# A change to a kernel

A Trainium2 kernel in raw Bass for eight cores. Each change is traced through the code before it is run; then its result is given, and at the end why.

## The inputs

From the reference program:

~~~python
kernel_name = 'mk_prb_d1_jaxref_1024_2c8306'
def setup_inputs(seed: int = 0):
    np.random.seed(seed)
    _w = jnp.asarray
    def _L0_attn_setup():
        import jax, jax.numpy as jnp
        import numpy as np
        B, T, E = (2, 2048, 1024)
        H, DH = (16, 64)
        DKV = 256
        DR = 32
        def _rope(x):
            d = x.shape[-1]
            t = x.shape[-2]
            half = d // 2
            inv = 1.0 / 10000.0 ** (jnp.arange(half, dtype=jnp.float32) / half)
            ang = jnp.arange(t, dtype=jnp.float32)[:, None] * inv[None, :]
            cos, sin = (jnp.cos(ang), jnp.sin(ang))
            x1, x2 = (x[..., :half], x[..., half:])
            return jnp.concatenate([x1 * cos - x2 * sin, x2 * cos + x1 * sin], axis=-1)
        key = jax.random.key(seed)
        ks = jax.random.split(key, 9)
        s = 0.02
        return {'x': jax.random.normal(ks[0], (B, T, E), dtype=jnp.float32), 'Wq': jax.random.normal(ks[1], (E, H * DH), dtype=jnp.float32) * s, 'Wqr': jax.random.normal(ks[2], (E, H * DR), dtype=jnp.float32) * s, 'Wkr': jax.random.normal(ks[3], (E, DR), dtype=jnp.float32) * s, 'Wkvd': jax.random.normal(ks[4], (E, DKV), dtype=jnp.float32) * s, 'Wku': jax.random.normal(ks[5], (DKV, H * DH), dtype=jnp.float32) * s, 'Wvu': jax.random.normal(ks[6], (DKV, H * DH), dtype=jnp.float32) * s, 'Wo': jax.random.normal(ks[7], (E, E), dtype=jnp.float32) * s, 'lobo_log': jnp.zeros((H,), dtype=jnp.float32)}
    _L0_attn_in = _L0_attn_setup()
    def _L0_ffn_setup():
        import jax, jax.numpy as jnp
        import numpy as np
        MANT_BITS = 8
        _PWL_X = jnp.linspace(-4.0, 4.0, 33, dtype=jnp.float32)
        _PWL_Y = 0.5 * _PWL_X * (1.0 + jax.lax.erf(_PWL_X / jnp.sqrt(jnp.float32(2.0))))
        def float2fix(x, mantissa_bits):
            s = jnp.float32(2.0 ** mantissa_bits)
            q = jnp.round(x * s) / s
            return x + jax.lax.stop_gradient(q - x)
        def pwlin_gelu_basic(x, mantissa_bits_in, mantissa_bits_out):
            xq = float2fix(x, mantissa_bits_in)
            y = jnp.interp(xq, _PWL_X, _PWL_Y)
            y = jnp.where(xq > 4.0, xq, jnp.where(xq < -4.0, jnp.float32(0.0), y))
            return float2fix(y, mantissa_bits_out)
        key = jax.random.key(seed)
        k_x, k_w1, k_b1, k_w2, k_b2 = jax.random.split(key, 5)
        dim, ff_dim = (1024, 4096)
        B, S = (32, 512)
        sc1 = 1.0 / np.sqrt(dim)
        sc2 = 1.0 / np.sqrt(ff_dim)
        return {'x': jax.random.normal(k_x, (B, S, dim), dtype=jnp.float32), 'w1': jax.random.uniform(k_w1, (dim, ff_dim), jnp.float32, -sc1, sc1), 'b1': jax.random.uniform(k_b1, (ff_dim,), jnp.float32, -sc1, sc1), 'w2': jax.random.uniform(k_w2, (ff_dim, dim), jnp.float32, -sc2, sc2), 'b2': jax.random.uniform(k_b2, (dim,), jnp.float32, -sc2, sc2)}
    _L0_ffn_in = _L0_ffn_setup()
    _d = {
        "L0_attn_x": _L0_attn_in["x"],
        "L0_attn_Wq": _L0_attn_in["Wq"],
        "L0_attn_Wqr": _L0_attn_in["Wqr"],
        "L0_attn_Wkr": _L0_attn_in["Wkr"],
        "L0_attn_Wkvd": _L0_attn_in["Wkvd"],
        "L0_attn_Wku": _L0_attn_in["Wku"],
        "L0_attn_Wvu": _L0_attn_in["Wvu"],
        "L0_attn_Wo": _L0_attn_in["Wo"],
        "L0_attn_lobo_log": _L0_attn_in["lobo_log"],
        "L0_ffn_w1": _L0_ffn_in["w1"],
        "L0_ffn_b1": _L0_ffn_in["b1"],
        "L0_ffn_w2": _L0_ffn_in["w2"],
        "L0_ffn_b2": _L0_ffn_in["b2"],
    }
    _x0 = _d["L0_attn_x"]
    _d["L0_attn_x"] = jax.random.normal(jax.random.fold_in(jax.random.key(seed), 1), (4, 4096, 1024), dtype=_x0.dtype)
    del _x0
    return _d
~~~

## The kernel

This version passes the check below. Parts that the changes do not touch are left out, as marked.

~~~python
import numpy as np
import ml_dtypes
from contextlib import ExitStack
import concourse.bass as bass
import concourse.mybir as mybir
from concourse.bass_utils import run_bass_kernel_spmd
F32 = mybir.dt.float32
BF16 = mybir.dt.bfloat16
AF = mybir.ActivationFunctionType
ALU = mybir.AluOpType
AX = mybir.AxisListType
B, T, E = 4, 4096, 1024
H = 16
FF = 4096
SCALE96 = float(np.float32(1.0) / np.sqrt(np.float32(96.0), dtype=np.float32))
NEG_BIG = -1.0e20
LN_EPS = 1e-5
ROUND = 49152.0
SEG = 3145728.0
UNITS = 40
PERIODS = 16
def host_tables(half):
# ... lines 23 to 31 left out
    cq = np.ascontiguousarray(np.tile(cos[tok_q].T, (8, 1)))
    sq = np.ascontiguousarray(np.tile(sin[tok_q].T, (8, 1)))
# ... lines 34 to 94 left out
def unit(u):
    for qb in range(4):
        if u < 4 * qb + 4:
            return qb, u, 512 - 128 * max(0, u - 4 * qb)
        u -= 4 * qb + 4
def build_program(nc):
    def din(name, shape):
        return nc.dram_tensor(name, shape, F32, kind="ExternalInput").ap()
    xbd, xtd = din("xb", [T, E]), din("xt", [E, 2048])
# ... lines 104 to 110 left out
    outd = nc.dram_tensor("out", [E, 2048], F32, kind="ExternalOutput").ap()
    w1bf = nc.dram_tensor("w1bf", [FF, E], BF16, kind="Internal").ap()
    w2bf = nc.dram_tensor("w2bf", [FF, E], BF16, kind="Internal").ap()
    wobf = nc.dram_tensor("wobf", [E, E], BF16, kind="Internal").ap()
    rsd = nc.dram_tensor("rsd", [T, 512], F32, kind="Internal").ap()
    keep = ExitStack()
    def sem(name):
        return keep.enter_context(nc.semaphore(name))
    s_bar, s_cst, s_wat = sem("bar"), sem("cst"), sem("wat")
    s_xin = [sem(f"xin{i}") for i in range(4)]
    s_tr = [sem(f"tr{i}") for i in range(4)]
    s_tabq = [sem(f"tabq{i}") for i in range(2)]
    s_tabk = [sem(f"tabk{i}") for i in range(2)]
    s_ln, s_vh, s_pmm, s_pa, s_pd = sem("ln"), sem("vh"), sem("pmm"), sem("pa"), sem("pd")
    s_var, s_std, s_wqt, s_wkt = sem("var"), sem("std"), sem("wqt"), sem("wkt")
    s_ini, s_qh, s_mrow = sem("ini"), [sem("qh0"), sem("qh1")], sem("mrow")
    s_st, s_ex, s_pv, s_yf = sem("st"), sem("ex"), sem("pv"), sem("yf")
    s_rp, s_mx, s_kev, s_mxf, s_tm, s_m3 = (sem("rp"), sem("mx"), sem("kev"),
                                            sem("mxf"), sem("tm"), sem("m3"))
    s_ytr, s_wf, s_row, s_vr = sem("ytr"), sem("wf"), sem("row"), sem("vr")
    s_w1 = [sem(f"w1l{i}") for i in range(4)]
    s_w2 = [sem(f"w2l{i}") for i in range(4)]
    s_wo, s_xt, s_rl = sem("wol"), [sem("xt0"), sem("xt1")], [sem("rl0"), sem("rl1")]
    s_rs, s_os = [sem("rs0"), sem("rs1")], [sem("os0"), sem("os1")]
    s_hmm, s_f, s_g, s_hq = sem("hmm"), sem("fev"), sem("gel"), sem("hq")
    s_v1, s_v2, s_v3, s_v4, s_v5, s_v6 = (sem(f"v{i}") for i in range(1, 7))
    s_out, s_oev, s_oa = sem("outm"), sem("oev"), sem("oa")
    def sb(stack, name, shape, dt):
        return stack.enter_context(nc.sbuf_tensor(name, shape, dt))
    XNQ = sb(keep, "xnTq", [128, 8, 2048], BF16)
    QC = sb(keep, "qc", [128, 8, 2048], BF16)
    c_tile = sb(keep, "c_tile", [128, H], F32)
    b1t, b2t = sb(keep, "b1t", [128, 32], F32), sb(keep, "b2t", [128, 8], F32)
    gb = sb(keep, "biases", [128, 3], F32)
    idn = sb(keep, "idn_sb", [128, 128], F32)
    idb = sb(keep, "idn_bf", [128, 128], BF16)
    tri = sb(keep, "tri_sb", [128, 2, 128], BF16)
    PS = keep.enter_context(nc.psum_tensor("ps", [128, 4096], F32))
    with ExitStack() as pa:
        latent = sb(pa, "latent", [128, 2, T], BF16)
        QR = sb(pa, "qr", [128, 2, 2, 2048], BF16)
        KR = sb(pa, "kr", [128, T], BF16)
        wku = sb(pa, "wku_sb", [128, 2, E], BF16)
        wvu = sb(pa, "wvu_sb", [128, 2, E], BF16)
        with ExitStack() as p:
# ... lines 156 to 159 left out
            SLAB = sb(p, "slab", [128, 2, 8, 256], BF16)
            WKVD = sb(p, "wkvd_sb", [128, 8, 256], BF16)
            WKR = sb(p, "wkr_sb", [128, 8, 64], BF16)
            WQ = sb(p, "wq_sb", [128, 8, 1024], BF16)
            WQR = sb(p, "wqr_sb", [128, 8, 512], BF16)
            CQ, SQ = sb(p, "cq_sb", [128, 2, 512], F32), sb(p, "sq_sb", [128, 2, 512], F32)
            CSK = sb(p, "csk_sb", [64, 2, 512], F32)
            RT = sb(p, "ropetmp", [128, 4, 512], F32)
        with ExitStack() as a:
            KA = sb(a, "ka", [128, 4, T], BF16)
            VA = sb(a, "va", [128, 2, 32, 130], BF16)
            QH = sb(a, "qh", [128, 3, 2048], BF16)
            ET = sb(a, "et", [128, 4, 2, 512], BF16)
            YT = sb(a, "ytok", [128, 2, 16, 128], BF16)
            MX = sb(a, "mx", [128, 16, 8], F32)
            MF = sb(a, "mf", [128, 2, 16], F32)
            M3 = sb(a, "m3", [16, 2, 3, 128], BF16)
            MR = sb(a, "mr", [16, 128], F32)
            RY = sb(a, "ry", [128, 2, 4, 2], F32)
    with ExitStack() as f:
        HQ0 = sb(f, "hq0", [128, 32, 512], BF16)
        WO = sb(f, "wo_sb", [128, 8, 1024], BF16)
        W1C = sb(f, "w1c", [128, 4, 8, 128], BF16)
        W2C = sb(f, "w2c", [128, 4, 8, 128], BF16)
        T1 = sb(f, "t1", [128, 3, 1024], F32)
        T2 = sb(f, "t2", [128, 2, 1024], F32)
        G0 = sb(f, "g0", [128, 2, 1024], F32)
        G1 = sb(f, "g1", [128, 2, 1024], F32)
        XT = sb(f, "xts", [128, 2, 512], F32)
        RL = sb(f, "rl", [128, 2, 512], F32)
        OT = sb(f, "ot", [128, 512], F32)
        OS = sb(f, "os", [128, 2, 512], F32)
    HQ = [HQ0[:], QC[:].rearrange("p a b -> p (a b)").rearrange("p (c t) -> p c t", t=512)]
    PSTEPS = projection_steps()
    PEND = {k: max(c for kind, _, _, c in PSTEPS if kind in k)
            for k in (("lat", "q"), ("kr", "qa", "qb"))}
    RING = ring_steps()
    def pbank(n):
        return PS[:, (n % 8) * 512:(n % 8) * 512 + 512]
    YB = PS[:, 0:260].rearrange("p (t c) -> p t c", c=65)
    def scores(U):
        lo = 512 + (U % 2) * 1024
        return PS[:, lo:lo + 1024].rearrange("p (k c) -> p k c", c=512)
    def ring_bank(slot):
        return PS[:, 2560:3584] if slot == 0 else PS[:, 3584:4096]
    def ring_upto(h, u):
        n = len(RING[h][1])
        done = sum(2 * unit(i)[2] for i in range(u + 1))
        return min(n, -(-n * done * 100 // (34816 * 86)))
    def ring_read(e, h, i):
        for back in (2,):
# ... lines 211 to 219 left out
            else:
                kind, count = RING[hh][1][j][0], RING[hh][1][j][7]
                e.wait_ge(s_mx if kind == "max" else s_kev, count)
    def tr_step(h):
        first, steps = RING[h]
        slot = (first + len(steps)) % 2
        return ring_bank(slot)[0:16, 0:128]
    def stage_end(e, stage):
        e.sem_inc(s_bar, 1)
        e.wait_ge(s_bar, 5 * stage)
    def kv_done(pair):
        return 16 * (pair + 1)
    def sp_program(e):
        def load_x(t):
            e.dma_start(out=xtile[:, t % 4, :], in_=xbd[t * 128:(t + 1) * 128, :]
                        ).then_inc(s_xin[t % 4], 16)
# ... lines 236 to 256 left out
        def load_q(h):
            d = QH[:, h % 3, :]
            r = (h % 8) * 16
            e.dma_start(out=d[0:64, :], in_=QC[(h % 2) * 64:(h % 2) * 64 + 64, h // 2, :]
                        ).then_inc(s_qh[h % 2], 16)
            for part in range(2):
                e.dma_start(out=d[64 + 16 * part:80 + 16 * part, :],
                            in_=QR[r:r + 16, part, h // 8, :]).then_inc(s_qh[h % 2], 16)
        def load_max(h):
            e.wait_ge(s_m3, h + 1)
            for i in range(3):
                e.dma_start(
                    out=QH[112 + i:113 + i, h % 3, :].rearrange("p (t c) -> p t c", c=128),
                    in_=M3[0:16, h % 2, i, :]).then_inc(s_mrow, 16)
# ... lines 271 to 283 left out
                e.dma_start(out=QC[:, pair, :].rearrange("p (k c) -> p k c", c=128),
                            in_=YT[:, pair % 2, :, :], transpose=True).then_inc(s_ytr, 16)
        e.wait_ge(s_ytr, 128)
        for i in range(2):
            e.wait_ge(s_qh[i], 384)
        e.wait_ge(s_mrow, 768)
        stage_end(e, 2)
        e.wait_ge(s_wf, 288)
        def load_w1(tg, fc):
            n = tg * 32 + fc
            if n >= 4:
                e.wait_ge(s_hmm, n - 3)
            e.dma_start(out=W1C[:, n % 4, :, :].rearrange("p a b -> p (a b)"),
                        in_=w1bf[fc * 128:(fc + 1) * 128, :]).then_inc(s_w1[n % 4], 16)
        def load_w2(tg, j):
            n = tg * 32 + j
            if n >= 4:
                m = n - 4
                e.wait_ge(s_oa, m + 1)
            e.dma_start(out=W2C[:, n % 4, :, :].rearrange("p a b -> p (a b)"),
                        in_=w2bf[j * 128:(j + 1) * 128, :]).then_inc(s_w2[n % 4], 16)
        def load_xt(n):
            blk, ft = n // 8, n % 8
            if n >= 2:
                e.wait_ge(s_oev, n - 1)
            e.dma_start(out=XT[:, n % 2, :], in_=xtd[ft * 128:(ft + 1) * 128,
                                                     blk * 512:(blk + 1) * 512]
                        ).then_inc(s_xt[n % 2], 16)
        def load_rs(n):
            if n == 0:
                for i in range(2):
                    e.wait_ge(s_rs[i], 256)
            if n >= 2:
                e.wait_ge(s_oev, 32 + n - 1)
            e.dma_start(out=RL[:, n % 2, :], in_=rsd[n * 128:(n + 1) * 128, :]
                        ).then_inc(s_rl[n % 2], 16)
        load_w1(0, 0)
        for d in range(8):
            e.dma_start(out=WO[:, d, :], in_=wobf[d * 128:(d + 1) * 128, :]
                        ).then_inc(s_wo, 16)
        load_w1(0, 1)
        load_xt(0)
        load_w1(0, 2)
        load_xt(1)
        for j in range(32):
            if j + 3 < 32:
                load_w1(0, j + 3)
            if j + 2 < 32:
                load_xt(j + 2)
        for tg in range(1, 5):
            for j in range(32):
                if tg < 4:
                    load_w1(tg, j)
                load_w2(tg - 1, j)
                if j % 4 == 1:
                    load_rs((tg - 1) * 8 + j // 4)
    def pool_program(e):
        def load_w(dst, src, n, landed):
            e.dma_start(out=dst[:, 0:n, :], in_=src.rearrange("(k p) c -> p k c", p=128)
                        ).then_inc(landed, 16)
        def load_csk(s):
            if s >= 2:
                e.wait_ge(s_pd, next(q[3] for q in PSTEPS if q[0] == "kr" and q[1] == s - 2))
            e.dma_start(out=CSK[:, s % 2, :], in_=cskd[:, s * 512:(s + 1) * 512]
                        ).then_inc(s_tabk[s % 2], 16)
        def load_cs(b):
            if b >= 2:
                e.wait_ge(s_pd, max(q[3] for q in PSTEPS if q[0] == "qa" and q[1] == b - 2))
            for dst, src in ((CQ, cqd), (SQ, sqd)):
                e.dma_start(out=dst[:, b % 2, :], in_=src[:, b * 512:(b + 1) * 512]
                            ).then_inc(s_tabq[b % 2], 16)
# ... lines 355 to 363 left out
        for s in range(8):
            if s == 0:
# ... lines 366 to 369 left out
                for dst, src in ((idb[:], idnd), (idn[:], idnd),
                                 (tri[:].rearrange("p a b -> p (a b)"), trid),
                                 (c_tile[:], lobod), (b1t[:], b1d), (b2t[:], b2d)):
                    e.dma_start(out=dst, in_=src).then_inc(s_cst, 16)
            if s + 2 < 8:
                load_csk(s + 2)
# ... lines 376 to 379 left out
        e.wait_ge(s_wqt, 32)
        e.wait_ge(s_cst, 96)
        for i in range(2):
            e.wait_ge(s_tabk[i], 64)
            e.wait_ge(s_tabq[i], 64)
        stage_end(e, 1)
        e.dma_start(out=ET[96:112, :, :, :].rearrange("p a b c -> p (a b c)")[:, 0:2048],
                    in_=tileqd).then_inc(s_row, 16)
        for hh in range(2):
            e.memset(VA[:, :, :, 65 * hh + 64:65 * hh + 65], 1.0).then_inc(s_ini, 1)
        casts = [(w1bf, w1d, i) for i in range(8)] + [(w2bf, w2d, i) for i in range(8)] \
            + [(wobf, wod, i) for i in range(2)]
        for i, (to, of, j) in enumerate(casts):
            e.wait_ge(s_ex, 32 * i + 8)
            e.dma_start(out=to[j * 512:(j + 1) * 512, :],
                        in_=of[j * 512:(j + 1) * 512, :]).then_inc(s_wf, 16)
        e.wait_ge(s_wf, 288)
        stage_end(e, 2)
        for n in range(32):
            e.wait_ge(s_oev, n + 1)
            blk, ft = n // 8, n % 8
            r = (blk * 8 + ft) * 128
            e.dma_start(out=rsd[r:r + 128, :], in_=OS[:, n % 2, :]).then_inc(s_rs[n % 2], 16)
        for n in range(32):
            blk, ft = n // 8, n % 8
            e.wait_ge(s_oev, 32 + n + 1)
            e.dma_start(out=outd[ft * 128:(ft + 1) * 128, blk * 512:(blk + 1) * 512],
                        in_=OS[:, n % 2, :]).then_inc(s_os[n % 2], 16)
        for i in range(2):
            e.wait_ge(s_os[i], 256)
    def pe_program(e):
        for n, (kind, s, part, _) in enumerate(PSTEPS):
            if n >= 8:
                k8, c8 = PSTEPS[n - 8][0], PSTEPS[n - 8][3]
                e.wait_ge(s_pa if k8 in ("lat", "q") else s_pd, c8)
            if n == 0:
                e.wait_ge(s_wat, 32)
            if kind == "q" and s == 0 and part == 0:
                e.wait_ge(s_wqt, 32)
            if kind == "lat" and part == 0:
                for i in range(4):
                    e.wait_ge(s_tr[i], 16 * (s + 1))
            bank = pbank(n)
            if kind in ("lat", "kr"):
                m = 128 if kind == "lat" else 64
                bv = bank[0:m, :].rearrange("p (i o c) -> p i o c", i=2, o=2)
                for o in range(2):
# ... lines 427 to 434 left out
            else:
                for dc in range(8):
# ... lines 437 to 441 left out
                    ins = e.matmul(bank, wt, XNQ[:, dc, s * 512:(s + 1) * 512],
                                   start=(dc == 0), stop=(dc == 7))
            ins.then_inc(s_pmm, 1)
        e.wait_ge(s_pmm, len(PSTEPS))
        stage_end(e, 1)
        def ring(h, i):
            kind, idx, slot, oi, at, w, _, _ = RING[h][1][i]
            bank = ring_bank(slot)
            ring_read(e, h, i)
            if kind == "max":
                hd = h + 1
                if oi == 0 and at == 0:
                    e.wait_ge(s_qh[hd % 2], 48 * (hd // 2 + 1))
                    e.wait_ge(s_kev, kv_done(hd // 2))
                last = at + w == 256 * (oi + 1)
                for m in range(0, w, 512):
                    wd = min(512, w - m)
                    masked = last and m + wd == w
                    ins = e.matmul(bank[:, m:m + wd],
                                   QH[0:112, hd % 3, oi * 128:(oi + 1) * 128],
                                   KA[0:112, hd % 4, at + m:at + m + wd],
                                   start=True, stop=not masked)
                    if masked:
                        ins = e.matmul(bank[:, m + wd - 256:m + wd - 128], idb[:], tri[:, 0, :],
                                       start=False, stop=True)
            else:
                pair = h // 2 + 1 if h >= 0 else 0
                if idx == 0 and h >= 1:
                    e.wait_ge(s_st, UNITS * h)
                if idx < 8:
                    for lc in range(2):
                        ins = e.matmul(bank[:, 0:512],
                                       wku[:, lc, pair * 128:(pair + 1) * 128],
                                       latent[:, lc, idx * 512:(idx + 1) * 512],
                                       start=(lc == 0), stop=(lc == 1))
                else:
                    for k in range(4):
                        kc = 4 * (idx - 8) + k
                        for lc in range(2):
                            ins = e.matmul(bank[:, k * 128:(k + 1) * 128],
                                           latent[:, lc, kc * 128:(kc + 1) * 128],
                                           wvu[:, lc, pair * 128:(pair + 1) * 128],
                                           start=(lc == 0), stop=(lc == 1))
            ins.then_inc(s_rp, 1)
        def transpose_max(h):
            ring_read(e, h, len(RING[h][1]))
            e.wait_ge(s_mxf, h + 2)
            e.transpose(tr_step(h), MF[:, (h + 1) % 2, :], idn[:]).then_inc(s_tm, 1)
        def weighted(U):
# ... lines 491 to 499 left out
            for k in range(2):
                for t in range(t0, 4):
                    ins = e.matmul(YB[:, t, :], ET[:, U % 4, k, (t - t0) * 128:(t - t0 + 1) * 128],
# ... lines 503 to 505 left out
                                   skip_group_check=True)
            ins.then_inc(s_pv, 1)
        e.wait_ge(s_ini, 9)
        for i in range(len(RING[-1][1])):
            ring(-1, i)
        transpose_max(-1)
        for U in range(UNITS * H):
# ... lines 513 to 519 left out
            for k in range(2):
# ... lines 521 to 525 left out
                if k == 0 and g >= 4 * qb:
                    ins = e.matmul(scores(U)[:, 0, 0:128], idb[:], tri[:, 1, :],
                                   start=False, stop=True)
            ins.then_inc(s_st, 1)
            for i in range(ring_upto(h, u - 1) if u else 0, ring_upto(h, u)):
                ring(h, i)
            if u == 37 and h < H - 1:
                transpose_max(h)
            if U >= 2:
# ... lines 535 to 537 left out
        e.wait_ge(s_pv, UNITS * H)
        stage_end(e, 2)
        def out_bank(n):
            return PS[:, 2048 + (n % 4) * 512:2048 + (n % 4) * 512 + 512]
        def hidden(tg, fc):
            n = tg * 32 + fc
            if n >= 4:
                e.wait_ge(s_f, n - 3)
            e.wait_ge(s_w1[n % 4], 16 * (n // 4 + 1))
            for dc in range(8):
                ins = e.matmul(PS[:, (n % 4) * 512:(n % 4) * 512 + 512], W1C[:, n % 4, dc, :],
                               XNQ[:, dc, tg * 512:(tg + 1) * 512],
                               start=(dc == 0), stop=(dc == 7))
            ins.then_inc(s_hmm, 1)
        def heads_out(n):
            blk, ft = n // 8, n % 8
            if n >= 4:
                e.wait_ge(s_oev, n - 3)
            if n == 0:
                e.wait_ge(s_wo, 128)
            for d in range(8):
                ins = e.matmul(out_bank(n), WO[:, d, ft * 128:(ft + 1) * 128],
                               QC[:, d, blk * 512:(blk + 1) * 512],
                               start=(d == 0), stop=(d == 7))
            ins.then_inc(s_out, 1)
        def second(tg, j):
            ft, g = j // 4, j % 4
            n = 32 + 8 * tg + ft
            m = tg * 32 + j
            if g == 0:
                e.wait_ge(s_oev, n - 3)
            e.wait_ge(s_w2[m % 4], 16 * (m // 4 + 1))
            if ft == 0:
                e.wait_ge(s_hq, tg * 16 + 4 * g + 4)
            for k in range(8):
                ins = e.matmul(out_bank(n), W2C[:, m % 4, k, :], HQ[tg % 2][:, 8 * g + k, :],
                               start=(g == 0 and k == 0), stop=(g == 3 and k == 7))
            ins.then_inc(s_oa, 1)
        for j in range(32):
            hidden(0, j)
            heads_out(j)
        for tg in range(1, 4):
            for j in range(32):
                hidden(tg, j)
                second(tg - 1, j)
        for j in range(32):
            second(3, j)
    def act_program(e):
        def std(t):
            e.wait_ge(s_var, t + 1)
            e.activation(mv[:, t % 4, 2:3], mv[:, t % 4, 1:2], AF.Sqrt, bias=gb[:, 2:3]
                         ).then_inc(s_std, 1)
        for t in range(5):
            std(t)
        for n, (kind, s, part, _) in enumerate(PSTEPS):
            if kind == "lat":
                if part == 0:
                    for t in range(4 * s + 5, min(4 * s + 9, 32)):
                        std(t)
                e.wait_ge(s_pmm, n + 1)
                e.activation(latent[:, part, s * 512:(s + 1) * 512], pbank(n), AF.Copy
                             ).then_inc(s_pa, 1)
            elif kind == "q":
                e.wait_ge(s_pmm, n + 1)
                e.activation(QC[:, part, s * 512:(s + 1) * 512], pbank(n), AF.Copy
                             ).then_inc(s_pa, 1)
        e.wait_ge(s_pa, PEND["lat", "q"])
        stage_end(e, 1)
        e.wait_ge(s_cst, 96)
        e.activation(c_tile[:], c_tile[:], AF.Exp).then_inc(s_ini, 1)
        steps_seen = 0
        def ring(h, i):
            nonlocal steps_seen
            steps_seen += 1
            kind, idx, slot = RING[h][1][i][:3]
            if kind != "kv":
                return
            bank = ring_bank(slot)
            pair = h // 2 + 1 if h >= 0 else 0
            e.wait_ge(s_rp, steps_seen)
            if idx < 8:
                for hh in range(2):
                    ins = e.activation(KA[0:64, (2 * pair + hh) % 4, idx * 512:(idx + 1) * 512],
                                       bank[64 * hh:64 * hh + 64, 0:512], AF.Copy)
            else:
                kc = 4 * (idx - 8)
                dst = VA[:, pair % 2, kc:kc + 4, :].rearrange("p k (h c) -> p k h c", c=65)
                ins = e.activation(dst[:, :, :, 0:64],
                                   bank[:, 0:512].rearrange("p (k h c) -> p k h c", k=4, h=2),
                                   AF.Copy)
            ins.then_inc(s_kev, 1)
        for i in range(len(RING[-1][1])):
            ring(-1, i)
        for U in range(UNITS * H):
# ... lines 632 to 636 left out
            e.activation(ET[:, U % 4, :, 0:w], scores(U)[:, :, 0:w], AF.Exp, scale=SCALE96
                         ).then_inc(s_ex, 1)
            for i in range(ring_upto(h, u - 1) if u else 0, ring_upto(h, u)):
                ring(h, i)
        e.wait_ge(s_ex, UNITS * H)
        stage_end(e, 2)
        def gelu(k):
            e.wait_ge(s_v2, k + 1)
            if k >= 2:
                e.wait_ge(s_hq, k - 1)
            e.activation(G0[:, k % 2, :], T2[:, k % 2, :], AF.Gelu, bias=gb[:, 0:1])
            e.activation(G1[:, k % 2, :], T2[:, k % 2, :], AF.Gelu, bias=gb[:, 1:2]
                         ).then_inc(s_g, 1)
        for k in range(64):
            tg, fp = k // 16, k % 16
            if k >= 3:
                e.wait_ge(s_v5, k - 2)
            for i in range(2):
                n = tg * 32 + 2 * fp + i
                e.wait_ge(s_hmm, n + 1)
                e.activation(T1[:, k % 3, 512 * i:512 * i + 512],
                             PS[:, (n % 4) * 512:(n % 4) * 512 + 512], AF.Identity,
                             bias=b1t[:, 2 * fp + i:2 * fp + i + 1]).then_inc(s_f, 1)
            if k >= 1:
                gelu(k - 1)
        gelu(63)
    def dve_program(e):
        done = 0
        def after(ins):
            nonlocal done
            done += 1
            ins.then_inc(s_vh, 1)
            e.wait_ge(s_vh, done)
        def ln_stats(t):
            b = t % 2
            x = xtile[:, t % 4, :]
            e.wait_ge(s_xin[t % 4], 16 * (t // 4 + 1))
            if t >= 2:
                e.wait_ge(s_var, t - 1)
            e.bn_stats(st[:, b, 0, :], x[:, 0:512])
            after(e.bn_stats(st[:, b, 1, :], x[:, 512:1024]))
            if t >= 4:
                e.wait_ge(s_ln, t - 3)
            e.bn_aggr(mv[:, t % 4, 0:2], st[:, b, :, :]).then_inc(s_var, 1)
        def ln_scale(t):
            e.wait_ge(s_std, t + 1)
            after(e.reciprocal(mv[:, t % 4, 3:4], mv[:, t % 4, 2:3]))
            if t >= 4:
                e.wait_ge(s_tr[t % 4], 16 * (t // 4))
            e.tensor_scalar(xnt[:, t % 4, :], xtile[:, t % 4, :], mv[:, t % 4, 0:1],
                            mv[:, t % 4, 3:4], ALU.subtract, ALU.mult).then_inc(s_ln, 1)
        def rope_k(n, s):
            bank = pbank(n)
            e.wait_ge(s_pmm, n + 1)
            if s >= 1:
                e.wait_ge(s_pd, PSTEPS[n][3] - 1)
            e.wait_ge(s_tabk[s % 2], 16 * (s // 2 + 1))
            e.tensor_tensor(RT[0:32, 0, :], bank[0:32, :], CSK[0:32, s % 2, :], ALU.mult)
            after(e.tensor_tensor(RT[0:32, 1, :], bank[32:64, :], CSK[32:64, s % 2, :],
                                  ALU.mult))
            e.tensor_tensor(KR[64:96, s * 512:(s + 1) * 512], RT[0:32, 0, :],
                            RT[0:32, 1, :], ALU.add).then_inc(s_pd, 1)
        def rope_q(n, b, g):
            lo, hi = pbank(n), pbank(n + 1)
# ... lines 701 to 703 left out
            e.wait_ge(s_tabq[b % 2], 32 * (b // 2 + 1))
            e.tensor_tensor(RT[:, 0, :], lo, c, ALU.mult)
            e.tensor_tensor(RT[:, 1, :], hi, s_, ALU.mult)
            e.tensor_tensor(RT[:, 2, :], hi, c, ALU.mult)
            after(e.tensor_tensor(RT[:, 3, :], lo, s_, ALU.mult))
            e.tensor_tensor(QR[:, 0, g, b * 512:(b + 1) * 512], RT[:, 0, :], RT[:, 1, :],
                            ALU.subtract)
            e.tensor_tensor(QR[:, 1, g, b * 512:(b + 1) * 512], RT[:, 2, :], RT[:, 3, :],
                            ALU.add).then_inc(s_pd, 1)
        def place(kind, s, part):
            return next(n for n, q in enumerate(PSTEPS) if q[:3] == (kind, s, part))
        def ln(t):
            if t < 32:
                ln_stats(t)
            if t >= 1:
                ln_scale(t - 1)
        e.memset(gb[:, 0:1], -SEG)
        e.memset(gb[:, 1:2], -SEG + 0.25)
        after(e.memset(gb[:, 2:3], LN_EPS))
        for t in range(5):
            ln(t)
        for s in range(8):
            for t in range(4 * s + 5, min(4 * s + 9, 33)):
                ln(t)
            rope_k(place("kr", s, 0), s)
# ... lines 729 to 731 left out
        e.wait_ge(s_pd, PEND["kr", "qa", "qb"])
        stage_end(e, 1)
        e.memset(MX[:], -3.0e38)
        for j in range(4):
            ins = e.tensor_copy(KA[64:128, j, :], KR[64:128, :])
            if j > 0:
                ins.then_inc(s_ini, 1)
        e.wait_ge(s_row, 16)
        tq = ET[96:112, :, :, :].rearrange("p a b c -> p (a b c)")[:, 0:2048]
# ... lines 741 to 744 left out
        def ring(h, i):
            nonlocal steps_seen
            steps_seen += 1
            kind, _, slot, oi, at, w, place_, _ = RING[h][1][i]
            if kind != "max":
                return
            e.wait_ge(s_rp, steps_seen)
            e.reduce_max(MX[:, oi, place_:place_ + 1], ring_bank(slot)[:, 0:w], axis=AX.X
                         ).then_inc(s_mx, 1)
        def row_max(h):
            e.wait_ge(s_mx, max(q[7] for q in RING[h][1] if q[0] == "max"))
            if h >= 1:
                e.wait_ge(s_tm, h)
            e.reduce_max(MF[:, (h + 1) % 2, :], MX[:], axis=AX.X).then_inc(s_mxf, 1)
        def split_max(h):
            m = tr_step(h)
            d = M3[:, (h + 1) % 2, :, :]
            e.wait_ge(s_tm, h + 2)
            if h >= 1:
                e.wait_ge(s_mrow, 48 * h)
            after(e.tensor_scalar(d[:, 0, :], m, -1.0, None, ALU.mult))
            after(e.scalar_tensor_tensor(MR[:], m, -1.0, d[:, 0, :], ALU.mult, ALU.subtract))
            after(e.tensor_copy(d[:, 1, :], MR[:]))
            e.tensor_tensor(d[:, 2, :], MR[:], d[:, 1, :], ALU.subtract).then_inc(s_m3, 1)
        def normalise(U):
            h, u = U // UNITS, U % UNITS
            qb, g, w = unit(u)
            if g != 4 * qb + 3:
                return
            n = 4 * h + qb
            r = RY[:, n % 2, :, :]
            e.wait_ge(s_pv, U + 1)
            if n >= 2:
                e.wait_ge(s_yf, n - 1)
            if h >= 4 and h % 2 == 0 and qb == 0:
                e.wait_ge(s_ytr, 16 * (h // 2 - 1))
            after(e.tensor_scalar(r[:, :, 0:1], YB[:, :, 64:65], c_tile[:, h:h + 1], None,
                                  ALU.add))
            after(e.reciprocal(r[:, :, 1:2], r[:, :, 0:1]))
            c = 64 * (h % 2)
            e.tensor_tensor(YT[:, (h // 2) % 2, 4 * qb:4 * qb + 4, c:c + 64],
                            YB[:, :, 0:64], r[:, :, 1:2].broadcast_to((128, 4, 64)),
                            ALU.mult).then_inc(s_yf, 1)
        for i in range(len(RING[-1][1])):
            ring(-1, i)
        row_max(-1)
        split_max(-1)
        for U in range(UNITS * H):
            h, u = U // UNITS, U % UNITS
            if h < H - 1:
                for i in range(ring_upto(h, u - 1) if u else 0, ring_upto(h, u)):
                    ring(h, i)
                if u == 36:
# ... lines 798 to 800 left out
            if U >= 2:
                normalise(U - 2)
        normalise(UNITS * H - 2)
        normalise(UNITS * H - 1)
        e.wait_ge(s_yf, 4 * H)
        stage_end(e, 2)
        def seg_index(k, part):
            a, b = T1[:, k % 3, :], T2[:, k % 2, :]
            if part == 0:
                e.wait_ge(s_f, 2 * k + 2)
                e.tensor_scalar(a, a, ROUND, None, ALU.add).then_inc(s_v1, 1)
            elif part == 1:
                e.wait_ge(s_v1, k + 1)
                if k >= 2:
                    e.wait_ge(s_g, k - 1)
                e.tensor_scalar(b, a, -ROUND - 0.125, SEG, ALU.add, ALU.add).then_inc(s_v2, 1)
            else:
                e.wait_ge(s_v2, k + 1)
                e.scalar_tensor_tensor(a, b, ROUND - SEG, a, ALU.add, ALU.subtract
                                       ).then_inc(s_v3, 1)
        def interpolate(k, part):
            tg, fp = k // 16, k % 16
            a, g0, g1 = T1[:, k % 3, :], G0[:, k % 2, :], G1[:, k % 2, :]
            if part == 0:
                e.wait_ge(s_g, k + 1)
                e.tensor_tensor(g1, g1, g0, ALU.subtract).then_inc(s_v4, 1)
            elif part == 1:
                e.wait_ge(s_v4, k + 1)
                e.wait_ge(s_v3, k + 1)
                e.scalar_tensor_tensor(g1, g1, -4.0, a, ALU.mult, ALU.mult).then_inc(s_v5, 1)
            elif part == 2:
                e.wait_ge(s_v5, k + 1)
                e.tensor_tensor(g0, g1, g0, ALU.add).then_inc(s_v6, 1)
            else:
                e.wait_ge(s_v6, k + 1)
                if tg >= 1:
                    e.wait_ge(s_out if tg == 1 else s_oa, 32 if tg == 1 else 32 * (tg - 1))
                e.tensor_scalar(
                    HQ[tg % 2][:, 2 * fp:2 * fp + 2, :].rearrange("p a b -> p (a b)"),
                    g0, ROUND, -ROUND, ALU.add, ALU.add).then_inc(s_hq, 1)
        def residual(n):
            e.wait_ge(s_out, n + 1)
            e.wait_ge(s_xt[n % 2], 16 * (n // 2 + 1))
            if n >= 2:
                e.wait_ge(s_rs[n % 2], 16 * (n // 2))
            bank = PS[:, 2048 + (n % 4) * 512:2048 + (n % 4) * 512 + 512]
            e.tensor_tensor(OS[:, n % 2, :], bank, XT[:, n % 2, :], ALU.add).then_inc(s_oev, 1)
        def total(n):
            m = 32 + n
            e.wait_ge(s_oa, 4 * n + 4)
            e.wait_ge(s_rl[n % 2], 16 * (n // 2 + 1))
            bank = PS[:, 2048 + (m % 4) * 512:2048 + (m % 4) * 512 + 512]
            ft = n % 8
            if n >= 2:
                e.wait_ge(s_os[n % 2], 16 * (n // 2))
            else:
                e.wait_ge(s_rs[n % 2], 256)
            e.wait_ge(s_oev, m)
            after(e.tensor_scalar(OT[:], bank, b2t[:, ft:ft + 1], ROUND, ALU.add, ALU.add))
            e.scalar_tensor_tensor(OS[:, n % 2, :], OT[:], -ROUND, RL[:, n % 2, :],
                                   ALU.add, ALU.add).then_inc(s_oev, 1)
        for k in range(64):
            tg, fp = k // 16, k % 16
            seg_index(k, 0)
            if k >= 1:
                interpolate(k - 1, 0)
            seg_index(k, 1)
            if k >= 1:
                interpolate(k - 1, 1)
            seg_index(k, 2)
            if k >= 1:
                interpolate(k - 1, 2)
                interpolate(k - 1, 3)
            if tg == 0:
                residual(2 * fp)
                residual(2 * fp + 1)
            elif fp % 2 == 1:
                total((tg - 1) * 8 + fp // 2)
        for part in range(4):
            interpolate(63, part)
        for n in range(24, 32):
            total(n)
    with nc.Block() as blk:
        blk.sync(sp_program)
        blk.tensor(pe_program)
        blk.vector(dve_program)
        blk.scalar(act_program)
        blk.gpsimd(pool_program)
def kernel(L0_attn_x, L0_attn_Wq, L0_attn_Wqr, L0_attn_Wkr, L0_attn_Wkvd,
           L0_attn_Wku, L0_attn_Wvu, L0_attn_Wo, L0_attn_lobo_log,
           L0_ffn_w1, L0_ffn_b1, L0_ffn_w2, L0_ffn_b2):
    def f32(a):
        return np.ascontiguousarray(np.asarray(a, dtype=np.float32))
# ... lines 894 to 899 left out
    base = {
# ... lines 901 to 909 left out
        "lobo_bc": f32(np.tile(np.asarray(L0_attn_lobo_log, np.float32)[None, :], (128, 1))),
# ... lines 911 to 933 left out
~~~

## The check

Each version is built for the chip and then run in the instruction-level simulator with its race detector on. The run must end, and the outputs must be finite and agree with the reference within bounds. A version can fail by a data race, a semaphore race, a deadlock, NaN or inf, wrong values, a read of memory that it has not written, or a refusal by the build. The simulator fills memory that was never written with NaN and refuses most reads of bytes that still belong to an earlier tile. The race detector takes semaphore waits and drains, with what follows from them, as order. Queue order serves between TensorE's matmuls and transposes, except in the row-tile case below; on another engine it does not order a compute instruction's write after an earlier compute instruction's read, whatever the distance. It also counts as data races, when nothing orders them, two engines on one PSUM bank and 32-partition quadrant, reads included; two matmuls from different row tiles of one tiling mode into one bank and quadrant; and two Pool instructions in which different Q7 cores both read or both write the same 16 partitions, the cores being counted from each operand's start partition. A wait on an engine's compute instruction covers its earlier compute instructions. Most reads of SBUF or PSUM bytes last written under another tensor's name are refused, padding included.

## Change 1, to the kernel above

~~~diff
--- before.py
+++ after.py
@@ -128,20 +128,22 @@
     s_rp, s_mx, s_kev, s_mxf, s_tm, s_m3 = (sem("rp"), sem("mx"), sem("kev"),
                                             sem("mxf"), sem("tm"), sem("m3"))
     s_ytr, s_wf, s_row, s_vr = sem("ytr"), sem("wf"), sem("row"), sem("vr")
-    s_w1 = [sem(f"w1l{i}") for i in range(4)]
-    s_w2 = [sem(f"w2l{i}") for i in range(4)]
+    s_w1 = [sem(f"w1l{i}") for i in range(6)]
+    s_w2 = [sem(f"w2l{i}") for i in range(6)]
     s_wo, s_xt, s_rl = sem("wol"), [sem("xt0"), sem("xt1")], [sem("rl0"), sem("rl1")]
     s_rs, s_os = [sem("rs0"), sem("rs1")], [sem("os0"), sem("os1")]
     s_hmm, s_f, s_g, s_hq = sem("hmm"), sem("fev"), sem("gel"), sem("hq")
-    s_v1, s_v2, s_v3, s_v4, s_v5, s_v6 = (sem(f"v{i}") for i in range(1, 7))
-    s_out, s_oev, s_oa = sem("outm"), sem("oev"), sem("oa")
+    s_rnd, s_seg, s_v3, s_v4, s_v5, s_v6 = (sem("rnd"), sem("seg"), sem("v3"), sem("v4"),
+                                            sem("v5"), sem("v6"))
+    s_out, s_oev, s_oa, s_b1 = sem("outm"), sem("oev"), sem("oa"), sem("b1")
     def sb(stack, name, shape, dt):
         return stack.enter_context(nc.sbuf_tensor(name, shape, dt))
     XNQ = sb(keep, "xnTq", [128, 8, 2048], BF16)
     QC = sb(keep, "qc", [128, 8, 2048], BF16)
     c_tile = sb(keep, "c_tile", [128, H], F32)
     b1t, b2t = sb(keep, "b1t", [128, 32], F32), sb(keep, "b2t", [128, 8], F32)
-    gb = sb(keep, "biases", [128, 3], F32)
+    gb = sb(keep, "biases", [128, 5], F32)
+    W1C = sb(keep, "w1c", [128, 6, 8, 128], BF16)
     idn = sb(keep, "idn_sb", [128, 128], F32)
     idb = sb(keep, "idn_bf", [128, 128], BF16)
     tri = sb(keep, "tri_sb", [128, 2, 128], BF16)
@@ -179,8 +181,7 @@
     with ExitStack() as f:
         HQ0 = sb(f, "hq0", [128, 32, 512], BF16)
         WO = sb(f, "wo_sb", [128, 8, 1024], BF16)
-        W1C = sb(f, "w1c", [128, 4, 8, 128], BF16)
-        W2C = sb(f, "w2c", [128, 4, 8, 128], BF16)
+        W2C = sb(f, "w2c", [128, 6, 8, 128], BF16)
         T1 = sb(f, "t1", [128, 3, 1024], F32)
         T2 = sb(f, "t2", [128, 2, 1024], F32)
         G0 = sb(f, "g0", [128, 2, 1024], F32)
@@ -287,56 +288,32 @@
         for i in range(2):
             e.wait_ge(s_qh[i], 384)
         e.wait_ge(s_mrow, 768)
-        stage_end(e, 2)
-        e.wait_ge(s_wf, 288)
         def load_w1(tg, fc):
             n = tg * 32 + fc
-            if n >= 4:
-                e.wait_ge(s_hmm, n - 3)
-            e.dma_start(out=W1C[:, n % 4, :, :].rearrange("p a b -> p (a b)"),
-                        in_=w1bf[fc * 128:(fc + 1) * 128, :]).then_inc(s_w1[n % 4], 16)
+            if n >= 6:
+                e.wait_ge(s_hmm, n - 5)
+            e.dma_start(out=W1C[:, n % 6, :, :].rearrange("p a b -> p (a b)"),
+                        in_=w1bf[fc * 128:(fc + 1) * 128, :]).then_inc(s_w1[n % 6], 16)
         def load_w2(tg, j):
             n = tg * 32 + j
-            if n >= 4:
-                m = n - 4
-                e.wait_ge(s_oa, m + 1)
-            e.dma_start(out=W2C[:, n % 4, :, :].rearrange("p a b -> p (a b)"),
-                        in_=w2bf[j * 128:(j + 1) * 128, :]).then_inc(s_w2[n % 4], 16)
-        def load_xt(n):
-            blk, ft = n // 8, n % 8
-            if n >= 2:
-                e.wait_ge(s_oev, n - 1)
-            e.dma_start(out=XT[:, n % 2, :], in_=xtd[ft * 128:(ft + 1) * 128,
-                                                     blk * 512:(blk + 1) * 512]
-                        ).then_inc(s_xt[n % 2], 16)
-        def load_rs(n):
-            if n == 0:
-                for i in range(2):
-                    e.wait_ge(s_rs[i], 256)
-            if n >= 2:
-                e.wait_ge(s_oev, 32 + n - 1)
-            e.dma_start(out=RL[:, n % 2, :], in_=rsd[n * 128:(n + 1) * 128, :]
-                        ).then_inc(s_rl[n % 2], 16)
-        load_w1(0, 0)
+            if n >= 6:
+                e.wait_ge(s_oa, n - 5)
+            e.dma_start(out=W2C[:, n % 6, :, :].rearrange("p a b -> p (a b)"),
+                        in_=w2bf[j * 128:(j + 1) * 128, :]).then_inc(s_w2[n % 6], 16)
+        e.wait_ge(s_wf, 288)
+        for fc in range(6):
+            load_w1(0, fc)
+        stage_end(e, 2)
         for d in range(8):
             e.dma_start(out=WO[:, d, :], in_=wobf[d * 128:(d + 1) * 128, :]
                         ).then_inc(s_wo, 16)
-        load_w1(0, 1)
-        load_xt(0)
-        load_w1(0, 2)
-        load_xt(1)
-        for j in range(32):
-            if j + 3 < 32:
-                load_w1(0, j + 3)
-            if j + 2 < 32:
-                load_xt(j + 2)
+        for fc in range(6, 32):
+            load_w1(0, fc)
         for tg in range(1, 5):
             for j in range(32):
                 if tg < 4:
                     load_w1(tg, j)
                 load_w2(tg - 1, j)
-                if j % 4 == 1:
-                    load_rs((tg - 1) * 8 + j // 4)
     def pool_program(e):
         def load_w(dst, src, n, landed):
             e.dma_start(out=dst[:, 0:n, :], in_=src.rearrange("(k p) c -> p k c", p=128)
@@ -395,16 +372,33 @@
                         in_=of[j * 512:(j + 1) * 512, :]).then_inc(s_wf, 16)
         e.wait_ge(s_wf, 288)
         stage_end(e, 2)
+        def load_xt(n):
+            blk, ft = n // 8, n % 8
+            e.dma_start(out=XT[:, n % 2, :], in_=xtd[ft * 128:(ft + 1) * 128,
+                                                     blk * 512:(blk + 1) * 512]
+                        ).then_inc(s_xt[n % 2], 16)
+        def load_rs(n):
+            e.dma_start(out=RL[:, n % 2, :], in_=rsd[n * 128:(n + 1) * 128, :]
+                        ).then_inc(s_rl[n % 2], 16)
+        load_xt(0)
+        load_xt(1)
         for n in range(32):
             e.wait_ge(s_oev, n + 1)
-            blk, ft = n // 8, n % 8
-            r = (blk * 8 + ft) * 128
-            e.dma_start(out=rsd[r:r + 128, :], in_=OS[:, n % 2, :]).then_inc(s_rs[n % 2], 16)
+            e.dma_start(out=rsd[n * 128:(n + 1) * 128, :], in_=OS[:, n % 2, :]
+                        ).then_inc(s_rs[n % 2], 16)
+            if n + 2 < 32:
+                load_xt(n + 2)
+        for i in range(2):
+            e.wait_ge(s_rs[i], 256)
+        load_rs(0)
+        load_rs(1)
         for n in range(32):
             blk, ft = n // 8, n % 8
             e.wait_ge(s_oev, 32 + n + 1)
             e.dma_start(out=outd[ft * 128:(ft + 1) * 128, blk * 512:(blk + 1) * 512],
                         in_=OS[:, n % 2, :]).then_inc(s_os[n % 2], 16)
+            if n + 2 < 32:
+                load_rs(n + 2)
         for i in range(2):
             e.wait_ge(s_os[i], 256)
     def pe_program(e):
@@ -543,9 +537,9 @@
             n = tg * 32 + fc
             if n >= 4:
                 e.wait_ge(s_f, n - 3)
-            e.wait_ge(s_w1[n % 4], 16 * (n // 4 + 1))
+            e.wait_ge(s_w1[n % 6], 16 * (n // 6 + 1))
             for dc in range(8):
-                ins = e.matmul(PS[:, (n % 4) * 512:(n % 4) * 512 + 512], W1C[:, n % 4, dc, :],
+                ins = e.matmul(PS[:, (n % 4) * 512:(n % 4) * 512 + 512], W1C[:, n % 6, dc, :],
                                XNQ[:, dc, tg * 512:(tg + 1) * 512],
                                start=(dc == 0), stop=(dc == 7))
             ins.then_inc(s_hmm, 1)
@@ -566,16 +560,18 @@
             m = tg * 32 + j
             if g == 0:
                 e.wait_ge(s_oev, n - 3)
-            e.wait_ge(s_w2[m % 4], 16 * (m // 4 + 1))
+            e.wait_ge(s_w2[m % 6], 16 * (m // 6 + 1))
             if ft == 0:
                 e.wait_ge(s_hq, tg * 16 + 4 * g + 4)
             for k in range(8):
-                ins = e.matmul(out_bank(n), W2C[:, m % 4, k, :], HQ[tg % 2][:, 8 * g + k, :],
+                ins = e.matmul(out_bank(n), W2C[:, m % 6, k, :], HQ[tg % 2][:, 8 * g + k, :],
                                start=(g == 0 and k == 0), stop=(g == 3 and k == 7))
             ins.then_inc(s_oa, 1)
-        for j in range(32):
-            hidden(0, j)
-            heads_out(j)
+        for j in range(36):
+            if j < 32:
+                hidden(0, j)
+            if j >= 4:
+                heads_out(j - 4)
         for tg in range(1, 4):
             for j in range(32):
                 hidden(tg, j)
@@ -640,15 +636,10 @@
                 ring(h, i)
         e.wait_ge(s_ex, UNITS * H)
         stage_end(e, 2)
-        def gelu(k):
-            e.wait_ge(s_v2, k + 1)
-            if k >= 2:
-                e.wait_ge(s_hq, k - 1)
-            e.activation(G0[:, k % 2, :], T2[:, k % 2, :], AF.Gelu, bias=gb[:, 0:1])
-            e.activation(G1[:, k % 2, :], T2[:, k % 2, :], AF.Gelu, bias=gb[:, 1:2]
-                         ).then_inc(s_g, 1)
-        for k in range(64):
+        def evacuate(k):
             tg, fp = k // 16, k % 16
+            if k == 0:
+                e.wait_ge(s_b1, 1)
             if k >= 3:
                 e.wait_ge(s_v5, k - 2)
             for i in range(2):
@@ -657,9 +648,35 @@
                 e.activation(T1[:, k % 3, 512 * i:512 * i + 512],
                              PS[:, (n % 4) * 512:(n % 4) * 512 + 512], AF.Identity,
                              bias=b1t[:, 2 * fp + i:2 * fp + i + 1]).then_inc(s_f, 1)
+        def rounded(k):
+            e.wait_ge(s_f, 2 * k + 2)
+            e.activation(T1[:, k % 3, :], T1[:, k % 3, :], AF.Identity, bias=gb[:, 3:4]
+                         ).then_inc(s_rnd, 1)
+        def segment(k):
+            e.wait_ge(s_rnd, k + 1)
+            if k >= 2:
+                e.wait_ge(s_g, 2 * k - 2)
+                e.wait_ge(s_v3, k - 1)
+            e.activation(T2[:, k % 2, :], T1[:, k % 3, :], AF.Identity, bias=gb[:, 4:5]
+                         ).then_inc(s_seg, 1)
+        def gelu(k, i):
+            e.wait_ge(s_seg, k + 1)
+            if k >= 2:
+                e.wait_ge(s_hq, k - 1)
+            g = (G0, G1)[i]
+            e.activation(g[:, k % 2, :], T2[:, k % 2, :], AF.Gelu, bias=gb[:, i:i + 1]
+                         ).then_inc(s_g, 1)
+        for k in range(65):
+            if k < 64:
+                evacuate(k)
             if k >= 1:
-                gelu(k - 1)
-        gelu(63)
+                gelu(k - 1, 0)
+            if k < 64:
+                rounded(k)
+            if k >= 1:
+                gelu(k - 1, 1)
+            if k < 64:
+                segment(k)
     def dve_program(e):
         done = 0
         def after(ins):
@@ -719,6 +736,8 @@
                 ln_scale(t - 1)
         e.memset(gb[:, 0:1], -SEG)
         e.memset(gb[:, 1:2], -SEG + 0.25)
+        e.memset(gb[:, 3:4], ROUND)
+        e.memset(gb[:, 4:5], SEG - ROUND)
         after(e.memset(gb[:, 2:3], LN_EPS))
         for t in range(5):
             ln(t)
@@ -804,33 +823,26 @@
         normalise(UNITS * H - 1)
         e.wait_ge(s_yf, 4 * H)
         stage_end(e, 2)
-        def seg_index(k, part):
-            a, b = T1[:, k % 3, :], T2[:, k % 2, :]
-            if part == 0:
-                e.wait_ge(s_f, 2 * k + 2)
-                e.tensor_scalar(a, a, ROUND, None, ALU.add).then_inc(s_v1, 1)
-            elif part == 1:
-                e.wait_ge(s_v1, k + 1)
-                if k >= 2:
-                    e.wait_ge(s_g, k - 1)
-                e.tensor_scalar(b, a, -ROUND - 0.125, SEG, ALU.add, ALU.add).then_inc(s_v2, 1)
-            else:
-                e.wait_ge(s_v2, k + 1)
-                e.scalar_tensor_tensor(a, b, ROUND - SEG, a, ALU.add, ALU.subtract
-                                       ).then_inc(s_v3, 1)
+        e.wait_ge(s_cst, 96)
+        e.tensor_scalar(b1t[:], b1t[:], -0.125, None, ALU.add).then_inc(s_b1, 1)
+        def offset(k):
+            e.wait_ge(s_seg, k + 1)
+            a = T1[:, k % 3, :]
+            e.scalar_tensor_tensor(a, T2[:, k % 2, :], ROUND - SEG, a, ALU.add, ALU.subtract
+                                   ).then_inc(s_v3, 1)
         def interpolate(k, part):
             tg, fp = k // 16, k % 16
             a, g0, g1 = T1[:, k % 3, :], G0[:, k % 2, :], G1[:, k % 2, :]
             if part == 0:
-                e.wait_ge(s_g, k + 1)
+                e.wait_ge(s_g, 2 * k + 2)
                 e.tensor_tensor(g1, g1, g0, ALU.subtract).then_inc(s_v4, 1)
             elif part == 1:
                 e.wait_ge(s_v4, k + 1)
                 e.wait_ge(s_v3, k + 1)
-                e.scalar_tensor_tensor(g1, g1, -4.0, a, ALU.mult, ALU.mult).then_inc(s_v5, 1)
+                e.scalar_tensor_tensor(g1, a, -0.125, g1, ALU.add, ALU.mult).then_inc(s_v5, 1)
             elif part == 2:
                 e.wait_ge(s_v5, k + 1)
-                e.tensor_tensor(g0, g1, g0, ALU.add).then_inc(s_v6, 1)
+                e.scalar_tensor_tensor(g0, g1, -4.0, g0, ALU.mult, ALU.add).then_inc(s_v6, 1)
             else:
                 e.wait_ge(s_v6, k + 1)
                 if tg >= 1:
@@ -861,21 +873,24 @@
                                    ALU.add, ALU.add).then_inc(s_oev, 1)
         for k in range(64):
             tg, fp = k // 16, k % 16
-            seg_index(k, 0)
             if k >= 1:
                 interpolate(k - 1, 0)
-            seg_index(k, 1)
+            offset(k)
             if k >= 1:
                 interpolate(k - 1, 1)
-            seg_index(k, 2)
+            if tg == 0 and fp >= 2:
+                residual(2 * fp - 4)
             if k >= 1:
                 interpolate(k - 1, 2)
+            if tg == 0 and fp >= 2:
+                residual(2 * fp - 3)
+            if tg == 1 and fp < 2:
+                residual(28 + 2 * fp)
+                residual(29 + 2 * fp)
+            if tg >= 1 and fp % 2 == 1:
+                total((tg - 1) * 8 + fp // 2)
+            if k >= 1:
                 interpolate(k - 1, 3)
-            if tg == 0:
-                residual(2 * fp)
-                residual(2 * fp + 1)
-            elif fp % 2 == 1:
-                total((tg - 1) * 8 + fp // 2)
         for part in range(4):
             interpolate(63, part)
         for n in range(24, 32):
~~~

### Trace

1. Hunks in order.
 - Semaphores: `s_w1` and `s_w2` grow from four to six each; `s_v1`, `s_v2` become `s_rnd`, `s_seg`; `s_b1` is added.
 - SBUF: `gb` grows to five columns; `W1C` moves to `keep` with six slots; `W2C` gets six slots.
 - SP: the first six `load_w1` move ahead of `stage_end(e, 2)`; `load_xt` and `load_rs` leave SP.
 - Pool: takes over `load_xt` and `load_rs`, with XT and RL in two slots.
 - PE: weight slots go modulo 6; `heads_out` runs four places behind `hidden(0, j)`.
 - ACT: `evacuate`, `rounded`, `segment` and a split `gelu` (two `s_g` increments per k).
 - DVE: two memsets, the `b1t` shift, `offset`, new interpolation forms, later residuals (28 to 31 at k = 16, 17).

2. Space. Does `W1C` in `keep` still fit the attention phase? It holds 6·8·128·2 = 12288 B.
 - `keep`: 32768 + 32768 + 12288 + 64 + 128 + 32 + 32 (`gb` padded) + 512 + 256 + 512 = 79360.
 - `pa`: 16384 + 16384 + 8192 + 4096 + 4096 = 49152.
 - `a`: 32768 + 16640 + 12288 + 8192 + 8192 + 512 + 128 + 1536 + 512 + 64 = 80832.
 - Sum: 209344 B. The Trainium skill, on SBUF size, gives about 208 KiB usable, so about 3.5 KB remain.
 - The projection scope has its first four lines left out, so its total cannot be formed. Its printed tiles take 58368 B, leaving about 26,000 B for the rest.

3. Early W1C loads. Can they read `w1bf` too soon or write bytes in use? `e.wait_ge(s_wf, 288)` precedes them, and 18 casts times 16 is 288. `W1C` shares no bytes with attention tiles. Pool's casts wait on `s_ex`, not on SP's barrier, so this wait can be met. Slot reuse: load n = 6 waits `s_hmm` 1, so `hidden` 0 has finished; n = 37 waits 32, covering index 31. PE waits `16 * (n // 6 + 1)`: 16 for n = 5, 32 for n = 6. One load per slot is in flight. W2C follows the same count with `s_oa`.

4. XT on Pool. Loads 0 and 1 follow `stage_end(e, 2)`, so earlier bytes under XT are released. For n = 0, `wait_ge(s_oev, 1)` then `load_xt(2)` refills slot 0 after residual 0; for n = 29, `s_oev` 30 precedes `load_xt(31)`. Residual n waits `16 * (n // 2 + 1)`. RL starts after both `s_rs` reach 256, and `load_rs(n + 2)` follows `s_oev` 33 + n. These orders hold.

5. ACT hazards. T1 slot k%3: `evacuate(k)` waits `s_v5` k-2, which is `interpolate(k-3, 1)`, the last reader. `rounded(k)` waits `s_f` 2k+2. `segment(k)` waits `s_rnd`, and for T2 reuse `s_g` 2k-2 (both gelus of k-2) and `s_v3` k-1 (`offset(k-2)`). `gelu(k, i)` waits `s_hq` k-1, after the last G0 read of k-2. `b1t` is rewritten after `s_cst` 96 and read after `s_b1`. The new `gb` columns are written before the `after(...)` memset, whose wait covers earlier instructions.

6. First trips of the delayed heads. PE runs hidden 0 to 3, then hidden 4 (`s_f` 1), heads 0, hidden 5, heads 1. DVE at k = 2 reaches `residual(0)`, needing `s_out` 1. Before it, `interpolate(1, 0)` needs `s_g` 4, issued by ACT at k = 2 after `evacuate(2)`, which needs hidden 4 and 5. Neither is blocked by a residual, because `heads_out(n)` waits on `s_oev` only from n = 4. The start moves.

7. A middle trip, k = 10. DVE waits for gelu 9, issued after `evacuate(10)`, which needs hidden 20 and 21. Before hidden 21 PE issues heads 16, waiting `s_oev` 13, which is residual 12, done at k = 8. DVE then takes residuals 16 and 17; heads 17 follows hidden 21 and needs residual 13, also from k = 8. No cycle.

8. The end of token group 0. At k = 15 DVE does residuals 26 and 27, so `s_oev` reaches 28. On PE, j = 32 to 35 issue heads 28 to 31; the last waits `s_oev` 28, which is met. PE then enters the tg = 1 loop: `hidden(1, 0)` with n = 32 waits `s_f` 29, met by `evacuate(14)`, and raises `s_hmm` to 33.

9. Next on PE is `second(0, 0)`: ft = 0, g = 0, n = 32, so `e.wait_ge(s_oev, n - 3)` asks for 29. That value needs `residual(28)`, now the fp = 0 trip of `if tg == 1 and fp < 2`, at k = 16. Can DVE reach it? Its k = 16 begins with `interpolate(15, 0)`, and that waits `s_g` 2·15 + 2 = 32.

10. `s_g` 32 needs `gelu(15, 1)`. ACT issues `gelu(15, 0)` and `gelu(15, 1)` in its own trip k = 16, after `evacuate(16)`. That call evacuates n = 32 and n = 33; for the second it waits `s_hmm` 34. `s_hmm` 34 is `hidden(1, 1)`, which PE issues after `second(0, 0)`.

11. Is there a way around? The loop is: PE `second(0, 0)` waits on DVE `residual(28)`; DVE stands at `interpolate(15, 0)`; that waits on ACT `gelu(15, 1)`; ACT stands in `evacuate(16)`; that waits on PE `hidden(1, 1)`, behind `second(0, 0)`. Each engine runs its own stream in order past a semaphore wait. Nothing but `residual` and `total` increments `s_oev`, and `total(0)` comes later still. The removed ordering put residuals 30 and 31 at k = 15, so `s_oev` stood at 32 before this point. No timing changes the cycle.

12. Remaining places. In `interpolate`, (a − 0.125)·(g1 − g0) then ·−4 + g0 agrees with a bias shifted by −0.125, where a = segment − rounded value. The rounding constant 49152 still rounds to 1/256, but −0.125 is a multiple of that step, so the shift commutes apart from ties, where the parity of 32 steps is unchanged. The operands are SBUF fp32 on ACT and DVE.

13. Weighing. The printed waits give ordered reuse up to k = 15, and the space sum that can be formed fits. The cycle at the tg 0 to tg 1 boundary is certain on every schedule and stops the program before any output store. The forecast is a deadlock; the remaining doubt is the unprinted part of the projection scope's space.

Verdict before the run: it deadlocks (chance of passing: 2 in 100).

### Result

The version deadlocked.

~~~text
DeadlockException: Deadlock detected!
simulate(): machine quiescent with 5 timeline(s) still parked — deadlock:
  Core 0: PE waits for DVE, DVE waits for ACT, ACT waits for PE.
  Core 0: PE is stuck at I-12675 (EventSemaphore, just before kernel.py:567): oev (Sem174) is 28 and must be >= 29. DVE I-17985 (TensorTensor, kernel.py:859) would add 1, but comes 12 instructions after I-17973, where DVE is stuck; 35 more instructions would add to it.
  Core 0: DVE is stuck at I-17973 (EventSemaphore, just before kernel.py:838): gel (Sem165) is 30 and must be >= 32. ACT I-21467 (Activation, kernel.py:667) would add 1, but comes 4 instructions after I-21463, where ACT is stuck; 97 more instructions would add to it.
  Core 0: ACT is stuck at I-21463 (EventSemaphore, just before kernel.py:648): hmm (Sem163) is 33 and must be >= 34. PE I-12695 (Matmult, kernel.py:542) would add 1, but comes 20 instructions after I-12675, where PE is stuck; 94 more instructions would add to it.
  Core 0: SP is stuck at I-398 (EventSemaphore, just before kernel.py:301): oa (Sem175) is 0 and must be >= 1. PE I-12685 (Matmult, kernel.py:567) would add 1, but comes 10 instructions after I-12675, where PE is stuck; 127 more instructions would add to it.
  Core 0: PL is stuck at I-22461 (EventSemaphore, just before kernel.py:387): oev (Sem174) is 28 and must be >= 29. DVE I-17985 (TensorTensor, kernel.py:859) would add 1, but comes 12 instructions after I-17973, where DVE is stuck; 35 more instructions would add to it.
~~~

## Trying a fix

Steps 9 to 11 found this cycle: PE wants `oev` 29 and has 28, DVE wants `gel` 32 and has 30, ACT wants `hmm` 34 and has 33. `residual(28)` must run before DVE stands at `interpolate(15, 0)`; draining all four late residuals at k = 15 supplies that.

~~~diff
--- before.py
+++ after.py
@@ -885,7 +885,7 @@
             if tg == 0 and fp >= 2:
                 residual(2 * fp - 3)
-            if tg == 1 and fp < 2:
-                residual(28 + 2 * fp)
-                residual(29 + 2 * fp)
+            if k == 15:
+                for n in range(28, 32):
+                    residual(n)
             if tg >= 1 and fp % 2 == 1:
                 total((tg - 1) * 8 + fp // 2)
~~~

At k = 15, heads 28 to 31 need `s_oev` 25 to 28, all supplied by residuals up to 27 just before. They have no `hidden` between them, so `s_oev` reaches 32 and `second(0, 0)` proceeds. XT and OS reuse keep their waits. At k = 17, `total(0)` needs `second(0, 3)`, whose `s_hq` 16 comes from k = 16. The remaining risk is a later fault hidden so far; the printed counts show none. Chance of passing: 90 in 100.

The patched version passed the check.

The run confirms that the cycle is gone and that it hid no second fault; the patched version was not run on a chip. The patch cures the fault but moves more than the cycle needs: `residual(28)` alone opens `second(0, 0)`. It gives up the later places of residuals 28 to 31. "must run before DVE stands" holds only for this PE order; delaying `second` behind `hidden` is another place.

## Why change 1 failed

The code decides the case: each engine's stream is in order past a semaphore wait, so a circle of such waits cannot open. Before the change, residuals 28 to 31 ran at k = 14 and 15, and each head followed its `hidden` directly, so they depended on no work behind `second(0, 0)`. A chip would hang too; the Trainium skill on debugging hangs names an unsatisfiable set of waits as a cause.

The trace in hindsight. The forecast of a deadlock was right. Steps 9 to 11 decided it, and step 8's counts match the message too.

Step 11 goes too far in one place: "The removed ordering put residuals 30 and 31 at k = 15, so `s_oev` stood at 32 before this point." In the old PE loop `heads_out(31)` followed `hidden(0, 31)`, and DVE's k = 15 residuals depended only on PE work before `second(0, 0)`. So 32 was reachable without further PE work, but it need not already have stood there when PE arrived.

Step 12 is slightly too strong where it says that "the shift commutes apart from ties". The shifted `b1t` and the sum in `evacuate` are each rounded to fp32, so a value very near a tie can also land on the neighbouring step of 1/256. The patched version keeps this arithmetic and agrees with the reference within the bounds of the check.

The patched version settles the doubt over the projection scope's space: it keeps the same allocations and builds.

To carry over. When one consumer loop is delayed against its producer in a software pipeline, check the first trip of the next phase: the undelayed work there may wait on results that sit behind producer work not yet issued on the same engine.
